# MLP hidden dimension cut into 128-row chunks, and the rotation's matrix-exponential set-up moved to later points in the first attention turns

A Trainium2 kernel in raw Bass, reviewed for correctness before it was run.

## The reference

~~~python
import numpy as np
import jax
import jax.numpy as jnp
def _softmax(x, axis=-1):
    return jax.nn.softmax(x, axis=axis)
def _gelu(x):
    return jax.nn.gelu(x, approximate=True)
def _silu(x):
    return jax.nn.silu(x)
def _sigmoid(x):
    return jax.nn.sigmoid(x)
def _layernorm(x, axis=-1, eps=1e-05):
    m = jnp.mean(x, axis=axis, keepdims=True)
    v = jnp.var(x, axis=axis, keepdims=True)
    return (x - m) / jnp.sqrt(v + eps)
def _scatter_add(tgt, idx, src, axis=0):
    return tgt.at[idx].add(src)
def _segment_sum(src, seg, n):
    return jax.ops.segment_sum(src, seg, n)
kernel_name = 'mk_cond_seq_d2_seqx_r8_bf2983'
def setup_inputs(seed: int=0):
    np.random.seed(seed)
    _w = jnp.asarray
    def _rec_inputs():
        import jax
        import jax.numpy as jnp
        _rk = jax.random.key(seed)
        x = 1.648e-05 + 1 * jax.random.normal(jax.random.fold_in(_rk, 1), (8, 256, 144), jnp.float32)
        _lenS = 256 - jax.random.randint(jax.random.fold_in(_rk, 7), (8,), 0, max(1, 256 // 4) + 1, jnp.int32)
        _lenS2 = 256 - jax.random.randint(jax.random.fold_in(_rk, 8), (8,), 0, max(1, 256 // 4) + 1, jnp.int32)
        cond_1152 = 0.00914911 + 1.00357 * jax.random.normal(jax.random.fold_in(_rk, 11), (8, 144), jnp.float32)
        return (x, cond_1152)
    x, cond_1152 = _rec_inputs()
    def _L0_cond_setup():
        import jax, jax.numpy as jnp
        import numpy as np
        B, L, C = (8, 128, 144)
        H = 16
        D = C // H
        FF = int(C * 4.0)
        EPS = 1e-06
        def _layernorm(x):
            mu = jnp.mean(x, axis=-1, keepdims=True)
            var = jnp.mean(jnp.square(x - mu), axis=-1, keepdims=True)
            return (x - mu) * jax.lax.rsqrt(var + EPS)
        def _modulate(x, shift, scale):
            return x * (1.0 + scale) + shift
        def _attention(h, W_qkv, b_qkv, W_proj, b_proj):
            b, l, c = h.shape
            qkv = h @ W_qkv + b_qkv
            qkv = qkv.reshape(b, l, 3, H, D)
            q, k, v = (qkv[:, :, 0], qkv[:, :, 1], qkv[:, :, 2])
            scale = D ** (-0.5)
            scores = jnp.einsum('blhd,bmhd->bhlm', q * scale, k)
            attn = jax.nn.softmax(scores, axis=-1)
            o = jnp.einsum('bhlm,bmhd->blhd', attn, v).reshape(b, l, c)
            return o @ W_proj + b_proj
        key = jax.random.key(seed)
        ks = jax.random.split(key, 12)
        s = 0.02
        return {'x': jax.random.normal(ks[0], (B, L, C), jnp.float32), 'c': jax.random.normal(ks[1], (B, 1, C), jnp.float32), 'W_qkv': jax.random.normal(ks[2], (C, 3 * C), jnp.float32) * s, 'b_qkv': jnp.zeros((3 * C,), jnp.float32), 'W_proj': jax.random.normal(ks[3], (C, C), jnp.float32) * s, 'b_proj': jnp.zeros((C,), jnp.float32), 'W_fc1': jax.random.normal(ks[4], (C, FF), jnp.float32) * s, 'b_fc1': jnp.zeros((FF,), jnp.float32), 'W_fc2': jax.random.normal(ks[5], (FF, C), jnp.float32) * s, 'b_fc2': jnp.zeros((C,), jnp.float32), 'W_ada': jax.random.normal(ks[6], (C, 6 * C), jnp.float32) * s, 'b_ada': jnp.zeros((6 * C,), jnp.float32)}
    _L0_cond_all = _L0_cond_setup()
    _L0_cond_in = {k: v for k, v in _L0_cond_all.items() if k in ('W_qkv', 'b_qkv', 'W_proj', 'b_proj', 'W_fc1', 'b_fc1', 'W_fc2', 'b_fc2', 'W_ada', 'b_ada')}
    del _L0_cond_all
    def _L1_cond_setup():
        import jax, jax.numpy as jnp
        import numpy as np
        from jax.scipy.linalg import expm
        N, D, COND_DIM = (144, 64, 144)
        B, T = (16, 128)
        def _rotation(cond, W, b):
            v = jax.nn.silu(cond) @ W.T + b
            iu, ju = jnp.triu_indices(D, k=1)
            A = jnp.zeros((cond.shape[0], D, D), dtype=v.dtype)
            A = A.at[:, iu, ju].set(v).at[:, ju, iu].set(-v)
            return expm(A)
        key = jax.random.key(seed)
        k1, k2, k3, k4, k5 = jax.random.split(key, 5)
        x = jax.random.normal(k1, (B, T, N), dtype=jnp.float32)
        cond = jax.random.normal(k2, (B, COND_DIM), dtype=jnp.float32)
        P = jax.random.normal(k3, (N, D), dtype=jnp.float32)
        n_skew = D * (D - 1) // 2
        bound = 1.0 / np.sqrt(COND_DIM)
        W = jax.random.uniform(k4, (n_skew, COND_DIM), minval=-bound, maxval=bound, dtype=jnp.float32)
        b = jax.random.uniform(k5, (n_skew,), minval=-bound, maxval=bound, dtype=jnp.float32)
        return {'x': x, 'cond': cond, 'P': P, 'W': W, 'b': b}
    _L1_cond_all = _L1_cond_setup()
    _L1_cond_in = {k: v for k, v in _L1_cond_all.items() if k in ('P', 'W', 'b')}
    del _L1_cond_all
    return {'x': x, 'cond_1152': cond_1152, 'L0_cond_W_qkv': _L0_cond_in['W_qkv'], 'L0_cond_b_qkv': _L0_cond_in['b_qkv'], 'L0_cond_W_proj': _L0_cond_in['W_proj'], 'L0_cond_b_proj': _L0_cond_in['b_proj'], 'L0_cond_W_fc1': _L0_cond_in['W_fc1'], 'L0_cond_b_fc1': _L0_cond_in['b_fc1'], 'L0_cond_W_fc2': _L0_cond_in['W_fc2'], 'L0_cond_b_fc2': _L0_cond_in['b_fc2'], 'L0_cond_W_ada': _L0_cond_in['W_ada'], 'L0_cond_b_ada': _L0_cond_in['b_ada'], 'L1_cond_P': _L1_cond_in['P'], 'L1_cond_W': _L1_cond_in['W'], 'L1_cond_b': _L1_cond_in['b']}
def reference(x, cond_1152, L0_cond_W_qkv, L0_cond_b_qkv, L0_cond_W_proj, L0_cond_b_proj, L0_cond_W_fc1, L0_cond_b_fc1, L0_cond_W_fc2, L0_cond_b_fc2, L0_cond_W_ada, L0_cond_b_ada, L1_cond_P, L1_cond_W, L1_cond_b):
    import jax
    import jax.numpy as jnp
    def _L0_cond_ref(x, c, W_qkv, b_qkv, W_proj, b_proj, W_fc1, b_fc1, W_fc2, b_fc2, W_ada, b_ada):
        import jax, jax.numpy as jnp
        import numpy as np
        B, L, C = (8, 128, 144)
        H = 16
        D = C // H
        FF = int(C * 4.0)
        EPS = 1e-06
        def _layernorm(x):
            mu = jnp.mean(x, axis=-1, keepdims=True)
            var = jnp.mean(jnp.square(x - mu), axis=-1, keepdims=True)
            return (x - mu) * jax.lax.rsqrt(var + EPS)
        def _modulate(x, shift, scale):
            return x * (1.0 + scale) + shift
        def _attention(h, W_qkv, b_qkv, W_proj, b_proj):
            b, l, c = h.shape
            qkv = h @ W_qkv + b_qkv
            qkv = qkv.reshape(b, l, 3, H, D)
            q, k, v = (qkv[:, :, 0], qkv[:, :, 1], qkv[:, :, 2])
            scale = D ** (-0.5)
            scores = jnp.einsum('blhd,bmhd->bhlm', q * scale, k)
            attn = jax.nn.softmax(scores, axis=-1)
            o = jnp.einsum('bhlm,bmhd->blhd', attn, v).reshape(b, l, c)
            return o @ W_proj + b_proj
        ada = jax.nn.silu(c) @ W_ada + b_ada
        shift_msa, scale_msa, gate_msa, shift_mlp, scale_mlp, gate_mlp = jnp.split(ada, 6, axis=-1)
        h = _modulate(_layernorm(x), shift_msa, scale_msa)
        x = x + gate_msa * _attention(h, W_qkv, b_qkv, W_proj, b_proj)
        h = _modulate(_layernorm(x), shift_mlp, scale_mlp)
        mlp = jax.nn.gelu(h @ W_fc1 + b_fc1, approximate=True) @ W_fc2 + b_fc2
        x = x + gate_mlp * mlp
        return x
    def _L1_cond_ref(x, cond, P, W, b):
        import jax, jax.numpy as jnp
        import numpy as np
        from jax.scipy.linalg import expm
        N, D, COND_DIM = (144, 64, 144)
        B, T = (16, 128)
        def _rotation(cond, W, b):
            v = jax.nn.silu(cond) @ W.T + b
            iu, ju = jnp.triu_indices(D, k=1)
            A = jnp.zeros((cond.shape[0], D, D), dtype=v.dtype)
            A = A.at[:, iu, ju].set(v).at[:, ju, iu].set(-v)
            return expm(A)
        U, _ = jnp.linalg.qr(P)
        R = _rotation(cond, W, b)
        z = jnp.einsum('btn,nd->btd', x, U)
        z_rot = jnp.einsum('btd,bde->bte', z, R)
        x_rot = x + jnp.einsum('btd,nd->btn', z_rot - z, U)
        return x_rot
    x = _L0_cond_ref(x, cond_1152[:, None, :], L0_cond_W_qkv, L0_cond_b_qkv, L0_cond_W_proj, L0_cond_b_proj, L0_cond_W_fc1, L0_cond_b_fc1, L0_cond_W_fc2, L0_cond_b_fc2, L0_cond_W_ada, L0_cond_b_ada)
    x = _L1_cond_ref(x, cond_1152, L1_cond_P, L1_cond_W, L1_cond_b)
    return x
_drawn_inputs = setup_inputs
def setup_inputs(seed=0):
    import zlib
    import numpy as np
    out = dict(_drawn_inputs(seed))
    spreads = {'L0_cond_b_qkv': (0.0, 0.8),
     'L0_cond_b_proj': (0.0, 0.503),
     'L0_cond_b_fc1': (0.0, 0.8),
     'L0_cond_b_fc2': (0.0, 0.49),
     'L0_cond_b_ada': (0.0, 0.503)}
    factors = {'L0_cond_W_qkv': 8.0,
     'L0_cond_W_proj': 8.0,
     'L0_cond_W_fc1': 5.329,
     'L0_cond_W_fc2': 4.932,
     'L0_cond_W_ada': 2.719}
    for name, (base, spread) in spreads.items():
        noise = np.random.default_rng([zlib.crc32(name.encode()), seed]).standard_normal(out[name].shape)
        drawn = base * np.exp(spread * noise) if base else spread * noise
        out[name] = jnp.asarray(drawn.astype(out[name].dtype))
    for name, factor in factors.items():
        out[name] = (out[name] * factor).astype(out[name].dtype)
    return out
~~~

## The kernel before

This version passed the check below.

Parts that the change does not touch are left out, as marked.

~~~python
from contextlib import ExitStack
import concourse.bass as bass
from concourse import mybir
F32 = mybir.dt.float32
BF16 = mybir.dt.bfloat16
ACT = mybir.ActivationFunctionType
ALU = mybir.AluOpType
AX = mybir.AxisListType
def cond_seq_program(nc, x, cond, w_qkv, b_qkv, w_proj, b_proj, w_fc1, b_fc1, w_fc2, b_fc2,
                     w_ada, b_ada, p_mat, w_rot, b_rot, out):
    B, L, C = x.shape
    H = 16
    D = C // H
    FF = w_fc1.shape[1]
    R = p_mat.shape[1]
    NV = w_rot.shape[0]
    LT = L // 128
    NT = B * LT
    CB = C - 128
    QC = 96
    NQ = 2 * C // QC
    FC = FF // 96
    G = H // 4
    SR = 6 * CB + 3
    KS = 96
    ATT_SCALE = float(D) ** -0.5
    ATT_EPS = 1e-6
    SQUARINGS = 14
    BP = B // 2
    VR = 16
    VP = NV // VR
    Q_RUNS = [(0, 0, 1, 3), (3, 1, 1, 2), (5, 2, 1, 1)]
    K_RUNS = [(5, 0, 1, 1), (3, 0, 2, 1), (0, 0, 3, 1)]
    ctx = ExitStack()
    with ctx:
        def sb(name, shape, dt=F32):
            return ctx.enter_context(nc.sbuf_tensor(name, shape, dt))
        def pb(name, shape, dt=F32):
            return ctx.enter_context(nc.psum_tensor(name, shape, dt))
        def sem(name):
            return ctx.enter_context(nc.semaphore(name))
        scr_ada = nc.dram_tensor("scr_ada", [B, 6 * C], F32, kind="Internal").ap()
        scr_v = nc.dram_tensor("scr_v", [B, NV], F32, kind="Internal").ap()
        scr_qk = nc.dram_tensor("scr_qk", [3, 2 * C, L], BF16, kind="Internal").ap()
# ... lines 45 to 49 left out
        wqk_a = sb("wqk_a", [128, 2 * C])
        wqkv_r = sb("wqkv_r", [SR, 3 * C], BF16)
        wfc1_r = sb("wfc1_r", [SR, FF], BF16)
        wqk_r = sb("wqk_r", [SR, 2 * C], BF16)
        wpart = sb("wpart", [CB + 1, 3, 3 * C + FF], BF16)
        wp_a = sb("wp_a", [128, C])
        wp_b = sb("wp_b", [CB + 1, C])
        wfc1_a = sb("wfc1_a", [128, FF])
        wfc1_b = sb("wfc1_b", [CB + 1, FF])
        wfc2 = sb("wfc2", [97, FC, C])
        wada_a = sb("wada_a", [128, 6 * C])
        wada_b = sb("wada_b", [CB + 1, 6 * C])
        pa = sb("pa", [128, R])
        pbm = sb("pbm", [CB, R])
        wr = sb("wr", [VP, VR, C])
        wrT_a = sb("wrT_a", [128, NV])
        late = sb("late", [128, NV])
        wrT_b = late[0:CB + 1, :]
        csb = sb("csb", [B, C])
# ... lines 69 to 83 left out
        qq = sb("qq", [2 * R, BP, 2, 2 * R])
        wrest = qq[0:CB + 1, :, :, :].rearrange("p b t r -> p (b t r)")[:, 0:3 * C + FF]
        ef = sb("ef", [2 * R, BP, 2, 2 * R])
        efs = sb("efs", [R, B, R])
# ... lines 88 to 133 left out
        nmb = sb("nmb", [128, LT, 2, H], BF16)
        nmT = sb("nmT", [2 * H, L], BF16)
        pex = sb("pex", [128, 4, 4, L])
        oT = sb("oT", [128, G, L])
        rden = sb("rden", [128, LT, H])
        otok = sb("otok", [128, LT, C + 1])
        oTa = sb("oTa", [128, L])
        oTb = sb("oTb", [CB + 1, L])
        res = sb("res", [128, LT, C])
        gT = pex[0:97, :, :, :].rearrange("p a b l -> p (a b) l")[:, 0:12, :].rearrange("p (s c) l -> p s c l", s=2)
        x2Ta = late[:, 0:L]
        x2Tb = late[0:CB, L:2 * L]
        zT = late[0:R, 2 * L:3 * L]
        x2c, osb = (late[:, at:at + 2 * LT * C].rearrange("p (s t c) -> p s t c", s=2, t=LT)
                    for at in (3 * L, 3 * L + 2 * LT * C))
        ps = [pb(f"ps{i}", [128, 512]) for i in range(2)]
        pst = [pb(f"pst{i}", [128, 4, L]) for i in range(2)]
        m6 = pb("m6", [128, 512])
        m7 = pb("m7", [128, 512])
        misc = {6: m6, 7: m7}
        S = {}
# ... lines 155 to 158 left out
        A_STAGES = {"X": 0, "P": 0, "S": 0, "M": 1, "F": 2, "N": 2}
        A_USES = {6: [("sq00", "S"), ("hT", "N"), ("sq01", "S"), ("qk01", "F"), ("nmT", "M"), ("tt0", "P"), ("oc", "P")],
                  7: [("oT0", "X"), ("oT1", "X"), ("oT2", "X"), ("oT3", "X"), ("qk2", "F"), ("tt1", "P"), ("proj", "P")]}
        A_FIRST, A_LAST = -2, B - 1
        B_STAGES = {"R": -2, "D": 0, "U": 1, "N": 2}
        B_USES = {6: [("x2T", "R"), ("w", "R"), ("hT", "N")], 7: [("z", "R"), ("fc2", "D")]}
        B_FIRST, B_LAST = -2, B + 1
        class Shared:
# ... lines 167 to 173 left out
            def claim(self, pe, name, b):
                bank, k = self.at(name, b)
                if not (isinstance(k, int) and k == 0):
                    pe.wait_ge(s(f"bank{bank}_drained"), k)
                return misc[bank]
# ... lines 179 to 195 left out
        UA = Shared(A_STAGES, A_USES, A_FIRST, {6: 0, 7: 0})
        UB = Shared(B_STAGES, B_USES, B_FIRST, {bank: (A_LAST - A_FIRST + 1) * len(names) for bank, names in A_USES.items()})
        def real(b):
            return not isinstance(b, int) or 0 <= b < B
        def squares(t):
            return not isinstance(t, int) or 0 <= t < SQUARINGS // 2
        def later(b):
            return not isinstance(b, int) or b > 0
        def run(eng, first, last, lo, hi, turn):
            for t in range(first, lo):
# ... lines 206 to 211 left out
        UNROLLED = 4
# ... lines 213 to 222 left out
        A_TURNS = (A_FIRST, A_LAST, 1, 5)
        B_TURNS = (B_FIRST, B_LAST, 2, 6)
# ... lines 225 to 228 left out
        ROTATED = [(0, 3, pst[1][0:R, 0:2, :].rearrange("p a l -> p (a l)")),
                   (3, 3, pst[1][0:R, 2:4, :].rearrange("p a l -> p (a l)")),
                   (6, B - 6, ps[1][0:R, :])]
        @block.sync
        def _(sp):
# ... lines 234 to 245 left out
            sp.dma_start(wqkv_a[:, :], w_qkv[0:128, :]).then_inc(s("wqkv_loaded"), 16)
            sp.dma_start(wqkv_b[0:CB, :], w_qkv[128:C, :]).then_inc(s("wqkv_loaded"), 16)
            sp.dma_start(wqkv_b[CB:CB + 1, :], b_qkv.rearrange("(a n) -> a n", a=1)).then_inc(s("wqkv_loaded"), 16)
            sp.dma_start(wp_a[:, :], w_proj[0:128, :]).then_inc(s("wp_loaded"), 16)
            sp.dma_start(wp_b[0:CB, :], w_proj[128:C, :]).then_inc(s("wp_loaded"), 16)
            sp.dma_start(wp_b[CB:CB + 1, :], b_proj.rearrange("(a n) -> a n", a=1)).then_inc(s("wp_loaded"), 16)
            sp.dma_start(wfc1_a[:, :], w_fc1[0:128, :]).then_inc(s("mlp_loaded"), 16)
            sp.dma_start(wfc1_b[0:CB, :], w_fc1[128:C, :]).then_inc(s("mlp_loaded"), 16)
            sp.dma_start(wfc1_b[CB:CB + 1, :], b_fc1.rearrange("(a n) -> a n", a=1)).then_inc(s("mlp_loaded"), 16)
            sp.dma_start(wfc2[0:96, :, :], w_fc2.rearrange("(c p) n -> p c n", p=96)).then_inc(s("mlp_loaded"), 16)
            sp.dma_start(wfc2[96:97, FC - 1, :], b_fc2.rearrange("(a n) -> a n", a=1)).then_inc(s("mlp_loaded"), 16)
            sp.wait_ge(s("ada_ready"), 2)
            sp.dma_start(scr_ada, ada[:, :]).then_inc(s("ada_written"), 16)
            sp.wait_ge(s("ada_written"), 16)
            for i, at in enumerate((2, 5)):
                sp.dma_start(gates[:, i, :, :], scr_ada[:, at * C:at * C + C].partition_broadcast(128)).then_inc(s("gates_loaded"), 16)
            sp.wait_ge(s("v_ready"), 4)
            sp.wait_ge(s("up_zeroed"), 1)
            sp.dma_start(scr_v, vsb).then_inc(s("v_written"), 16)
            sp.wait_ge(s("v_written"), 16)
# ... lines 266 to 271 left out
            sp.wait_ge(s("wpart_ready"), 6)
            for dst, at, n in ((wqkv_r, 0, 3 * C), (wfc1_r, 3 * C, FF)):
                for i, part in enumerate((0, 1, 2, 0, 1, 0)):
                    sp.dma_start(dst[CB * i:CB * i + CB, :], wpart[0:CB, part, at:at + n]).then_inc(s("wstack_loaded"), 16)
                sp.dma_start(dst[6 * CB:SR, :], wpart[CB:CB + 1, :, at:at + n]).then_inc(s("wstack_loaded"), 16)
            def modulation(b, slot, at, n):
                if later(n):
                    sp.wait_ge(s("ms_loaded"), n * 16)
                    settled(sp, "sp")
                if not isinstance(n, int) or n >= 2:
                    sp.wait_ge(s("h_step"), n * 5 - 5)
                settled(sp, "sp")
                sp.dma_start(ms[:, slot, :], scr_ada[bass.ds(b, 1), at:at + 2 * C].rearrange("a n -> (a n)").partition_broadcast(128)
                             ).then_inc(s("ms_loaded"), 16)
            def turn_a(t, par):
# ... lines 287 to 334 left out
        def _(pool):
            def zero_then_select(t, view, pattern, base, fill, name):
                nc.gpsimd.memset(t, 0.0).then_inc(s(name), 1)
                pool.wait_ge(s(name), 1)
                nc.gpsimd.affine_select(out=view, in_=view, compare_op=ALU.not_equal, fill=fill, base=base,
                                        pattern=pattern, channel_multiplier=1).then_inc(s(name), 1)
# ... lines 341 to 345 left out
            for i in range(2):
                zero_then_select(ew[:, i, :], ew[:, i, :], [[-1, R]], -1, 1.0, f"ew{i}_ready")
                pool.wait_ge(s(f"ew{i}_ready"), 2)
                nc.gpsimd.memset(ew[0:1, i, R - 1:R], 1.0).then_inc(s(f"ew{i}_ready"), 1)
            nc.gpsimd.memset(sgn[:, :], -1.0).then_inc(s("signs_set_up"), 1)
# ... lines 351 to 355 left out
            nc.gpsimd.memset(ks[0:KS, :, :, :], 0.0).then_inc(s("stacks_zeroed"), 1)
            pool.wait_ge(s("stacks_zeroed"), 2)
            nc.gpsimd.memset(ks[KS:128, :, :, :], 1.0).then_inc(s("stacks_zeroed"), 1)
            pool.wait_ge(s("stacks_zeroed"), 3)
            nc.gpsimd.memset(ve[:, :, :, :, :], 0.0).then_inc(s("ve_zeroed"), 1)
            pool.wait_ge(s("ve_zeroed"), 1)
            nc.gpsimd.memset(ve[:, :, :, :, D:D + 1], 1.0).then_inc(s("ve_zeroed"), 1)
            pool.wait_ge(s("ident_ready"), 2)
            nc.gpsimd.tensor_copy(identb[:, :], ident[:, :]).then_inc(s("identb_ready"), 1)
            def by_channel(src, dst):
                for k in range(2):
                    nc.gpsimd.tensor_copy(dst[:, C * k:C * k + C].rearrange("p (d h) -> p d h", h=H),
                                          src[:, C * k:C * k + C].rearrange("p (h d) -> p d h", d=D)).then_inc(s("wqk_ready"), 1)
            pool.wait_ge(s("wqkv_loaded"), 48)
            pool.wait_ge(s("mlp_loaded"), 80)
            for n, (w, at, width) in enumerate(((wqkv_b, 0, 3 * C), (wfc1_b, 3 * C, FF))):
                cols = slice(at, at + width)
                nc.gpsimd.tensor_copy(wpart[:, 0, cols], w[:, :]).then_inc(s("wpart_ready"), 1)
                pool.wait_ge(s("wpart_ready"), 2 * n + 1)
                nc.gpsimd.tensor_tensor(wrest[:, cols], w[:, :], wpart[:, 0, cols], ALU.subtract).then_inc(s("wpart_ready"), 1)
            pool.wait_ge(s("wpart_ready"), 4)
            nc.gpsimd.tensor_copy(wpart[:, 1, :], wrest[:, :]).then_inc(s("wpart_ready"), 1)
            pool.wait_ge(s("wpart_ready"), 5)
            nc.gpsimd.tensor_tensor(wpart[:, 2, :], wrest[:, :], wpart[:, 1, :], ALU.subtract).then_inc(s("wpart_ready"), 1)
            by_channel(wqkv_a, wqk_a)
            pool.wait_ge(s("signs_set_up"), 2)
            pool.wait_ge(s("q_ready"), 2)
            with pool.Fori(0, R // 8) as i:
                for u in range(8):
                    done = i * 72 + 9 * u
                    def finished(ins):
                        ins.then_inc(s("sign_step"), 1)
                    def then(ins, k, fixed=False):
                        finished(ins)
                        pool.wait_ge(s("sign_step"), done + k)
                        if fixed:
                            settled(pool, "sign_step")
                    old, new = q1[:, u % 2, :], q1[:, 1 - u % 2, 0:R]
                    col = bass.ds(i * 8 + u, 1)
# ... lines 395 to 399 left out
                    nc.gpsimd.tensor_tensor(sgn[:, 3:4], old[:, 0:1], pm[:, col], ALU.mult).then_inc(s("sign_column"), 1)
                    pool.wait_ge(s("sign_step"), done + 5)
                    finished(nc.gpsimd.tensor_tensor(sgn[:, 4:5], sgn[:, 2:3], sgn[:, 0:1], ALU.pow))
                    pool.wait_ge(s("sign_step"), done + 6)
                    pool.wait_ge(s("sign_column"), i * 8 + u + 1)
                    then(nc.gpsimd.tensor_tensor(sgn[:, 5:6], sgn[:, 3:4], sgn[:, 4:5], ALU.mult), 7)
                    then(nc.gpsimd.tensor_tensor(q1u[:, :], q1r[:, 1:R + 1], sgn[:, 5:6].to_broadcast([R, R]), ALU.mult), 8)
                    then(nc.gpsimd.tensor_tensor(new, old[:, 1:R + 1], q1u[:, :], ALU.add), 9)
        @block.scalar
        def _(act):
# ... lines 410 to 412 left out
            def siluT():
                act.wait_ge(s("siluT_filled"), 1)
                nc.scalar.copy(siluT_a[:, :], ps[0][:, 0:B]).then_inc(s("siluT_ready"), 1)
                nc.scalar.copy(siluT_b[:, :], ps[0][0:CB + 1, B:2 * B]).then_inc(s("siluT_ready"), 1)
            def conditioning():
                act.wait_ge(s("ada_filled"), 1)
                for i in range(4):
                    n = 6 * C // 4
                    nc.scalar.copy(ada[:, n * i:n * i + n], ps[1][32 * i:32 * i + B, 0:n]).then_inc(s("ada_copied"), 1)
            def wrT(i, a):
                def copy():
                    name, dst, bank, k = ("wrTa", wrT_a, misc[6 + i % 2], 128) if a else ("wrTb", wrT_b, ps[i % 2], CB)
                    act.wait_ge(s(f"{name}_filled"), i + 1)
                    nc.scalar.copy(dst[0:k, :].rearrange("k (p r) -> k r p", r=VR)[:, 4 * i:4 * i + 4, :],
# ... lines 427 to 446 left out
            nc.scalar.activation(qn[:, 1:2], qn[:, 0:1], ACT.Sqrt).then_inc(s("qn_root"), 1)
            def evac_hT(u, b, slot):
                m = u.await_fill(act, "hT", b)
                if u is UA and (not isinstance(b, int) or b >= 2):
# ... lines 451 to 455 left out
            def turn_a(t, par):
# ... lines 457 to 499 left out
                if real(t + 2):
                    act.wait_ge(s("values_filled"), t + 3)
                    if real(t):
                        UA.await_drain(act, "oT3", t)
                    nc.scalar.copy(ve[:, par, :, :, 0:D], values_psum.rearrange("p (t h d) -> p t h d", t=LT, d=D)).then_inc(s("values_used"), 1)
                if real(t):
                    m = UA.await_fill(act, "oc", t)
# ... lines 507 to 516 left out
            def turn_b(t, par):
# ... lines 518 to 520 left out
                    UB.drained(nc.scalar.copy(x2Tb[:, :], m[0:CB, L:2 * L]), "x2T")
                    m = UB.await_fill(act, "z", t - 2)
                    UB.drained(nc.scalar.copy(zT[:, :], m[0:R, 0:L]), "z")
                if real(t + 1):
                    b = t + 1
                    act.wait_ge(s("fc1_filled"), b + 1)
                    slot = (par + 1) % 2
                    if not isinstance(b, int) or b >= 2:
                        UB.await_drain(act, "fc2", b - 2)
                    nc.scalar.activation(gT[0:96, slot, 0:4, :], pst[slot][0:96, :, :], ACT.Gelu_apprx_tanh)
                    nc.scalar.activation(gT[0:96, slot, 4:6, :], ps[slot][0:96, :].rearrange("p (c l) -> p c l", c=2),
                                         ACT.Gelu_apprx_tanh).then_inc(s("gelu_done"), 1)
                if real(t + 2):
                    evac_hT(UB, t + 2, par)
            run(act, *B_TURNS, turn_b)
        @block.vector
        def _(dve):
            steps = [0]
            def then(ins, name="dve_step"):
                steps[0] += 1
                ins.then_inc(s("dve_step"), 1)
# ... lines 542 to 611 left out
            nc.vector.tensor_scalar(q1[:, 0, 0:R], qa[0:R, :], 0.5, None, ALU.mult).then_inc(s("q_ready"), 1)
            def scaled_matrix():
                dve.wait_ge(s("up_loaded"), 16 * (R - 1))
                dve.wait_ge(s("ub_zeroed"), 1)
# ... lines 616 to 620 left out
                for i in range(2):
                    nc.vector.tensor_scalar(aa[:, :, i, :], q0[:, :, :], (-1.0) ** i * 2.0 ** -SQUARINGS, None, ALU.mult).then_inc(s("aa_ready"), 1)
            def polynomial():
                dve.wait_ge(s("a2_filled"), 1)
                dve.wait_ge(s("aa_ready"), 2)
# ... lines 626 to 649 left out
            def rotated_basis():
# ... lines 651 to 659 left out
                for e in range(2):
                    half = slice(R * e, R * e + R)
                    nc.vector.tensor_tensor(efs[:, BP * e:BP * e + BP, :], ef[half, :, 1, half], ss[half, :].unsqueeze(1).to_broadcast([R, BP, R]),
                                            ALU.mult).then_inc(s("efs_ready"), 1)
# ... lines 664 to 666 left out
            def wide(v):
                return v.unsqueeze(1).to_broadcast([128, LT, C])
            def modulate(n, slot, u, b):
                dve.wait_ge(s("normed"), n + 1)
                dve.wait_ge(s("ms_loaded"), n * 16 + 16)
                nc.vector.tensor_tensor(hs[:, :, :], hb[:, :, :], wide(ms[:, slot, C:2 * C]), ALU.mult).then_inc(s("scaled"), 1)
                dve.wait_ge(s("scaled"), n + 1)
                if later(b):
                    u.await_drain(dve, "hT", b - 1)
                nc.vector.tensor_tensor(h[:, :, :], hs[:, :, :], wide(ms[:, slot, 0:C]), ALU.add).then_inc(s("h_step"), 1)
                rem = h[:, :, 128:C]
                def stacked(first, count):
# ... lines 679 to 700 left out
                                               gates[:, which, bass.ds(b, 1), :].to_broadcast([128, LT, C]), ALU.mult)
            def turn_a(t, par):
                def maxima(us):
                    for u in us:
                        if real(t + 1):
                            k, lt = u // 2, u % 2
                            dve.wait_ge(s("max_filled"), (t + 1) * 16 + u + 1)
                            nc.vector.tensor_reduce(nm[:, lt, 2 * k:2 * k + 2], ps[u % 2][:, :].rearrange("p (h l) -> p h l", h=2),
                                                    AX.X, ALU.max, negate=True).then_inc(s("max_done"), 1)
                if isinstance(t, int) and t in (-2, -1):
                    (scaled_matrix if t == -2 else polynomial)()
                if isinstance(t, int) and t == A_LAST:
                    dve.wait_ge(s("x1_ready"), B)
                    tile_statistics(range(NT - LT))
                    tile_aggregates(range(NT - LT), 2 * NT + NT - LT)
                squared(0, 0, t)
                if real(t + 2):
                    normalise(t + 2, t + 2)
                    modulate(t + 2, par, UA, t + 2)
                maxima(range(0, 8))
# ... lines 721 to 728 left out
                squared(1, 0, t)
                if real(t):
                    for lt in range(LT):
                        m = UA.await_fill(dve, f"tt{lt}", t)
                        mh = m[:, :].rearrange("p (h e) -> p h e", e=32)
                        nc.vector.reciprocal(rden[:, lt, :], mh[:, :, D]).then_inc(s("rden_ready"), 1)
                        dve.wait_ge(s("rden_ready"), t * LT + lt + 1)
                        UA.drained(nc.vector.tensor_tensor(otok[:, lt, 0:C].rearrange("p (h d) -> p h d", d=D), mh[:, :, 0:D],
                                                           rden[:, lt, :].unsqueeze(2).to_broadcast([128, H, D]), ALU.mult), f"tt{lt}")
                if real(t + 2):
                    b = t + 2
                    UA.await_drain(dve, "qk2", b)
                    nc.vector.tensor_tensor(qkr[:, :, :], qk32[:, :, :], parts[:, 0, :, :], ALU.subtract).then_inc(s("rest_ready"), 1)
                    dve.wait_ge(s("rest_ready"), b + 1)
                    if later(b):
                        dve.wait_ge(s("part1_written"), b * 16)
                    nc.vector.tensor_copy(parts[:, 1, :, :], qkr[:, :, :]).then_inc(s("mid_ready"), 1)
                    dve.wait_ge(s("mid_ready"), b + 1)
                    if later(b):
                        dve.wait_ge(s("part2_written"), b * 16)
                    nc.vector.tensor_tensor(parts[:, 2, :, :], qkr[:, :, :], parts[:, 1, :, :], ALU.subtract).then_inc(s("low_ready"), 1)
                squared(1, 1, t)
                if real(t):
                    m = UA.await_fill(dve, "proj", t)
                    dve.wait_ge(s("x1_ready"), t + 1)
                    UA.drained(gated(m, t, 0), "proj")
                    UA.await_drain(dve, "proj", t)
                    xb = xin[:, bass.ds(t * LT, LT), :]
                    nc.vector.tensor_tensor(xb, xb, res[:, :, :], ALU.add).then_inc(s("x1_ready"), 1)
                if isinstance(t, int) and t == -1:
                    exponential_of_scaled()
            dve.sem_inc(s("x1_ready"), 1)
            dve.wait_ge(s("gates_loaded"), 32)
            dve.wait_ge(s("ve_zeroed"), 2)
            dve.wait_ge(s("h_one"), 2)
            run(dve, *A_TURNS, turn_a)
            dve.wait_ge(s("x1_ready"), B + 1)
            tile_statistics(range(NT - LT, NT))
            tile_aggregates(range(NT - LT, NT), 4 * NT - LT)
            variance(2)
            deviation(2)
            nc.vector.memset(gT[96:97, :, FC - 1, :], 1.0).then_inc(s("gT_one"), 1)
            def turn_b(t, par):
                if real(t + 2):
                    normalise(t + 2, t + 2 + B)
                    modulate(t + 2 + B, par, UB, t + 2)
                if real(t - 2):
                    b = t - 2
                    m = UB.await_fill(dve, "w", b)
                    dve.wait_ge(s("out_written"), b * 16 + 16)
                    nc.vector.tensor_tensor(osb[:, par, :, :], m[:, 0:LT * C].rearrange("p (t c) -> p t c", t=LT),
# ... lines 780 to 782 left out
                if real(t):
# ... lines 784 to 786 left out
                    nc.vector.tensor_tensor(x2c[:, par, :, :], xin[:, bass.ds(t * LT, LT), :], res[:, :, :], ALU.add).then_inc(s("x2_ready"), 1)
                if isinstance(t, int) and t == 1:
                    rotated_basis()
            run(dve, *B_TURNS, turn_b)
        @block.tensor
        def _(pe):
# ... lines 793 to 801 left out
            def siluT():
                pe.wait_ge(s("ones_ready"), 1)
                pe.wait_ge(s("silu_ready"), 1)
                tr(ps[0][:, 0:B], silu[:, 0:128], ident[0:B, 0:B])
                tr(ps[0][0:CB + 1, B:2 * B], silu[:, 128:C + 1], ident[0:B, 0:B]).then_inc(s("siluT_filled"), 1)
            def quarters(bank, weights, n, part):
                a, w = (siluT_a, siluT_b)[part], weights[part]
# ... lines 809 to 811 left out
            def conditioning(part):
                if part == 0:
                    pe.wait_ge(s("siluT_ready"), 2)
                    pe.wait_ge(s("wada_loaded"), 48)
                last = quarters(ps[1], (wada_a, wada_b), 6 * C // 4, part)
                if part == 1:
                    last.then_inc(s("ada_filled"), 1)
            def wrT(i, a):
                def transposes():
# ... lines 821 to 823 left out
                    if i >= 2:
                        pe.wait_ge(s("wrTa_ready" if a else "wrTb_ready"), i - 1)
                    bank, lo, hi = (misc[6 + i % 2], 0, 128) if a else (ps[i % 2], 128, C)
                    for r in range(4):
                        last = tr(bank[0:hi - lo, VP * r:VP * r + VP], wr[:, 4 * i + r, lo:hi], ident[0:VP, 0:VP])
                    last.then_inc(s("wrTa_filled" if a else "wrTb_filled"), 1)
                return transposes
            def entries(part):
# ... lines 832 to 849 left out
            eliminations(pe, eliminate, between)
            pe.wait_ge(s("inv_step"), R + 1)
            tr(pst[1][0:R, 0, 0:R], gm[:, R + 1:2 * R + 1], ident[0:R, 0:R]).then_inc(s("linvT_filled"), 1)
            pe.wait_ge(s("linvT_ready"), 1)
            mm(pst[0][0:R, 0, 0:C], linvT[:, :], pT[:, :], start=True, stop=True).then_inc(s("qtu_filled"), 1)
            pe.wait_ge(s("qt_ready"), 1)
            tr(pst[1][:, 0, 0:R], qt[0:R, 0:128], ident[0:R, 0:R])
            tr(pst[1][0:CB, 0, R:2 * R], qt[0:R, 128:C], ident[0:R, 0:R]).then_inc(s("q_filled"), 1)
            def transpose_upper():
                pe.wait_ge(s("ub_ready"), 2)
                for p in range(BP):
                    last = tr(blocks(pst[0])[:, p, :], ub[:, p, :], ident[:, :])
                last.then_inc(s("upT_filled"), 1)
            def square_matrix():
                pe.wait_ge(s("aa_ready"), 2)
                for p in range(BP):
                    last = mm(blocks(pst[1])[:, p, :], aa[:, p, 1, :], aa[:, p, 0, :], start=True, stop=True)
                last.then_inc(s("a2_filled"), 1)
            def times_square():
                pe.wait_ge(s("qq_ready"), 2)
                pe.wait_ge(s("values_used"), 2)
                o = pst[0][:, :, :].rearrange("p a (e n) -> p a e n", e=2)
                for p in range(BP):
# ... lines 873 to 903 left out
            def turn_a(t, par):
                def use(name, b, make):
                    if real(b):
                        make(b)
                    else:
                        UA.skip(pe, name, b)
                def qk(name, chunks):
                    def make(b):
                        UA.await_drain(pe, "hT", b)
                        m = UA.claim(pe, name, b)
                        for c in chunks:
                            cols = slice(QC * c, QC * c + QC)
                            last = project(m[0:QC, (c % 2) * L:(c % 2) * L + L], wqk_a[:, cols], wqk_r[:, cols],
# ... lines 917 to 962 left out
                def scores(g):
                    if not real(t):
                        return
                    if g == 0:
                        pe.wait_ge(s("shift_loaded"), t * 16 + 16)
                        if real(t + 1):
                            pe.wait_ge(s("values_used"), t + 2)
                        if not later(t):
                            pe.wait_ge(s("ef_ready"), 1)
# ... lines 972 to 978 left out
                def weighted(g):
                    def make(b):
                        m = UA.claim(pe, f"oT{g}", b)
                        for mt in range(LT):
                            pe.wait_ge(s("exp_done"), b * 8 + 2 * g + mt + 3)
                            for j in range(4):
                                last = mm(m[32 * j:32 * j + 32, 0:L], ve[:, par, mt, 4 * g + j, :], pex[:, (2 * g + mt) % 4, j, :],
                                          start=(mt == 0), stop=(mt == LT - 1))
                        UA.filled(last, f"oT{g}")
# ... lines 988 to 994 left out
                def square(level, i):
# ... lines 996 to 999 left out
                    if level == 1:
                        UA.await_drain(pe, f"sq0{i}", t)
                        pe.wait_ge(s("max_done"), (t + 1) * 16 + 17 + i)
                        m = ps[i]
                    else:
                        if later(t):
                            pe.wait_ge(s(f"sq1{i}_drained"), t)
                        else:
                            pe.wait_ge(s("ef_ready"), 1)
                        m = UA.claim(pe, f"sq0{i}", t)
                    o = m[:, :].rearrange("p (b e n) -> p b e n", b=2, e=2)
                    for b in range(2):
                        for e in range(2):
                            last = mm(o[:, b, e, :], ef[:, 2 * i + b, 1 - e, :], ef[:, 2 * i + b, e, :], start=True, stop=True)
                    if level == 0:
                        UA.filled(last, f"sq0{i}")
                    else:
                        last.then_inc(s(f"sq1{i}_filled"), 1)
                def next_hT(b):
                    transpose_h(UA, b, b)
                if isinstance(t, int) and t == -2:
                    transpose_upper()
                scores(0)
                square(0, 0)
                scores(1)
                weighted(0)
                scores(2)
                weighted(1)
                use("hT", t + 2, next_hT)
                max_scores(range(0, 4))
                scores(3)
                max_scores(range(4, 6))
                weighted(2)
                max_scores(range(6, 8))
                square(0, 1)
                max_scores(range(8, 10))
                weighted(3)
                max_scores(range(10, 12))
                qk("qk01", (0, 1))
                max_scores(range(12, 14))
                qk("qk2", (2,))
                max_scores(range(14, 16))
                square(1, 0)
                use("nmT", t + 1, shift)
                square(1, 1)
                by_token(0)
                by_token(1)
                if real(t + 2):
                    values(t + 2)
                use("oc", t, channels)
                use("proj", t, projection)
                if isinstance(t, int) and t in (-2, -1):
                    (square_matrix if t == -2 else times_square)()
            run(pe, *A_TURNS, turn_a)
            pe.wait_ge(s("mlp_loaded"), 80)
            pe.wait_ge(s("gT_one"), 1)
            pe.wait_ge(s("exp_done"), 8 * B + 2)
            def turn_b(t, par):
                def use(name, b, make):
                    if real(b):
                        make(b)
                    else:
                        UB.skip(pe, name, b)
                def up_projection(chunks):
                    b, slot = t + 1, (par + 1) % 2
                    if not real(b):
                        return
                    if chunks[0] == 0:
                        UB.await_drain(pe, "hT", b)
                        if not isinstance(b, int) or b >= 2:
                            pe.wait_ge(s("gelu_done"), b - 1)
                    for c in chunks:
                        o = pst[slot][0:96, c, :] if c < 4 else ps[slot][0:96, L * (c - 4):L * (c - 4) + L]
                        cols = slice(96 * c, 96 * c + 96)
                        last = project(o, wfc1_a[:, cols], wfc1_r[:, cols], hTa[:, slot, :], hTr[:, slot, :])
                    if chunks[-1] == FC - 1:
                        last.then_inc(s("fc1_filled"), 1)
                def x2_channels(b):
                    pe.wait_ge(s("x2_ready"), b + 1)
                    m = UB.claim(pe, "x2T", b)
                    UB.filled(two_chunks(m, x2c[:, par, :, :]), "x2T")
                def down_projection(b):
                    pe.wait_ge(s("gelu_done"), b + 1)
                    m = UB.claim(pe, "fc2", b)
                    for lt in range(LT):
                        for c in range(FC):
                            k = 97 if c == FC - 1 else 96
                            last = mm(m[:, C * lt:C * lt + C], gT[0:k, par, c, 128 * lt:128 * lt + 128], wfc2[0:k, c, :],
                                      start=(c == 0), stop=(c == FC - 1))
                    UB.filled(last, "fc2")
                def coordinates(b):
                    UB.await_drain(pe, "x2T", b)
                    m = UB.claim(pe, "z", b)
                    UB.filled(project(m[0:R, 0:L], qa[:, :], qb[:, :], x2Ta[:, :], x2Tb[:, :]), "z")
                def rotation(b):
                    UB.await_drain(pe, "z", b)
                    m = UB.claim(pe, "w", b)
                    for lt in range(LT):
                        last = mm(m[:, C * lt:C * lt + C], zT[:, 128 * lt:128 * lt + 128],
                                  fq[:, bass.ds(b, 1), :].rearrange("p a n -> p (a n)"), start=True, stop=True)
                    UB.filled(last, "w")
                use("x2T", t - 2, x2_channels)
                up_projection(range(0, 3))
                use("z", t - 2, coordinates)
                up_projection(range(3, FC))
                use("w", t - 2, rotation)
                use("hT", t + 2, lambda b: transpose_h(UB, b, b + B))
                use("fc2", t, down_projection)
                if isinstance(t, int) and t == 1:
                    rotate_basis()
            run(pe, *B_TURNS, turn_b)
_INS = ['x', 'cond_1152', 'L0_cond_W_qkv', 'L0_cond_b_qkv', 'L0_cond_W_proj', 'L0_cond_b_proj', 'L0_cond_W_fc1',
        'L0_cond_b_fc1', 'L0_cond_W_fc2', 'L0_cond_b_fc2', 'L0_cond_W_ada', 'L0_cond_b_ada', 'L1_cond_P',
        'L1_cond_W', 'L1_cond_b']
_OUTS = [((8, 256, 144), 'float32')]
def kernel(**inputs):
# ... lines 1116 to 1121 left out
    for name in _INS:
        a = _np.ascontiguousarray(inputs[name])
        arrays[f"in_{name}_dram"] = a
        args.append(nc.dram_tensor(f"in_{name}_dram", a.shape, _mybir.dt.from_np(a.dtype), kind="ExternalInput").ap())
    for i, (shape, dtype) in enumerate(_OUTS):
        dt = _mybir.dt.from_np(_np.dtype(dtype))
        args.append(nc.dram_tensor(f"out_{i}_dram", shape, dt, kind="ExternalOutput").ap())
# ... lines 1129 to 1132 left out
~~~

## The change

The hidden dimension of 576 is cut into four chunks of 128 and one of 64 instead of six of 96. The up projection, the GELU and the down projection then need five chunks, and the fc2 bias rides as row 64 of the short chunk against a row of ones. The rotation's set-up leaves the start of turns -2 and -1: `transpose_upper`, `scaled_matrix` and `polynomial` go to the end or middle of those turns, and `square_matrix` goes from the end of turn -2 to the middle of turn -1. The first layer norms and projections then no longer queue behind it.

~~~diff
--- before.py
+++ after.py
@@ -18,9 +18,10 @@
     NT = B * LT
     CB = C - 128
     QC = 96
     NQ = 2 * C // QC
-    FC = FF // 96
+    FC = FF // 128
+    FL = FF - 128 * FC
     G = H // 4
     SR = 6 * CB + 3
     KS = 96
     ATT_SCALE = float(D) ** -0.5
@@ -55,9 +56,9 @@
         wp_a = sb("wp_a", [128, C])
         wp_b = sb("wp_b", [CB + 1, C])
         wfc1_a = sb("wfc1_a", [128, FF])
         wfc1_b = sb("wfc1_b", [CB + 1, FF])
-        wfc2 = sb("wfc2", [97, FC, C])
+        wfc2 = sb("wfc2", [128, FC + 1, C])
         wada_a = sb("wada_a", [128, 6 * C])
         wada_b = sb("wada_b", [CB + 1, 6 * C])
         pa = sb("pa", [128, R])
         pbm = sb("pbm", [CB, R])
@@ -139,9 +140,9 @@
         otok = sb("otok", [128, LT, C + 1])
         oTa = sb("oTa", [128, L])
         oTb = sb("oTb", [CB + 1, L])
         res = sb("res", [128, LT, C])
-        gT = pex[0:97, :, :, :].rearrange("p a b l -> p (a b) l")[:, 0:12, :].rearrange("p (s c) l -> p s c l", s=2)
+        gT = pex[:, :, :, :].rearrange("p a b l -> p (a b) l")[:, 0:2 * FC + 2, :].rearrange("p (s c) l -> p s c l", s=2)
         x2Ta = late[:, 0:L]
         x2Tb = late[0:CB, L:2 * L]
         zT = late[0:R, 2 * L:3 * L]
         x2c, osb = (late[:, at:at + 2 * LT * C].rearrange("p (s t c) -> p s t c", s=2, t=LT)
@@ -251,10 +252,11 @@
             sp.dma_start(wp_b[CB:CB + 1, :], b_proj.rearrange("(a n) -> a n", a=1)).then_inc(s("wp_loaded"), 16)
             sp.dma_start(wfc1_a[:, :], w_fc1[0:128, :]).then_inc(s("mlp_loaded"), 16)
             sp.dma_start(wfc1_b[0:CB, :], w_fc1[128:C, :]).then_inc(s("mlp_loaded"), 16)
             sp.dma_start(wfc1_b[CB:CB + 1, :], b_fc1.rearrange("(a n) -> a n", a=1)).then_inc(s("mlp_loaded"), 16)
-            sp.dma_start(wfc2[0:96, :, :], w_fc2.rearrange("(c p) n -> p c n", p=96)).then_inc(s("mlp_loaded"), 16)
-            sp.dma_start(wfc2[96:97, FC - 1, :], b_fc2.rearrange("(a n) -> a n", a=1)).then_inc(s("mlp_loaded"), 16)
+            sp.dma_start(wfc2[:, 0:FC, :], w_fc2[0:128 * FC, :].rearrange("(c p) n -> p c n", p=128)).then_inc(s("mlp_loaded"), 16)
+            sp.dma_start(wfc2[0:FL, FC, :], w_fc2[128 * FC:FF, :]).then_inc(s("mlp_loaded"), 16)
+            sp.dma_start(wfc2[FL:FL + 1, FC, :], b_fc2.rearrange("(a n) -> a n", a=1)).then_inc(s("mlp_loaded"), 16)
             sp.wait_ge(s("ada_ready"), 2)
             sp.dma_start(scr_ada, ada[:, :]).then_inc(s("ada_written"), 16)
             sp.wait_ge(s("ada_written"), 16)
             for i, at in enumerate((2, 5)):
@@ -366,9 +368,9 @@
                 for k in range(2):
                     nc.gpsimd.tensor_copy(dst[:, C * k:C * k + C].rearrange("p (d h) -> p d h", h=H),
                                           src[:, C * k:C * k + C].rearrange("p (h d) -> p d h", d=D)).then_inc(s("wqk_ready"), 1)
             pool.wait_ge(s("wqkv_loaded"), 48)
-            pool.wait_ge(s("mlp_loaded"), 80)
+            pool.wait_ge(s("mlp_loaded"), 96)
             for n, (w, at, width) in enumerate(((wqkv_b, 0, 3 * C), (wfc1_b, 3 * C, FF))):
                 cols = slice(at, at + width)
                 nc.gpsimd.tensor_copy(wpart[:, 0, cols], w[:, :]).then_inc(s("wpart_ready"), 1)
                 pool.wait_ge(s("wpart_ready"), 2 * n + 1)
@@ -526,11 +528,10 @@
                     act.wait_ge(s("fc1_filled"), b + 1)
                     slot = (par + 1) % 2
                     if not isinstance(b, int) or b >= 2:
                         UB.await_drain(act, "fc2", b - 2)
-                    nc.scalar.activation(gT[0:96, slot, 0:4, :], pst[slot][0:96, :, :], ACT.Gelu_apprx_tanh)
-                    nc.scalar.activation(gT[0:96, slot, 4:6, :], ps[slot][0:96, :].rearrange("p (c l) -> p c l", c=2),
-                                         ACT.Gelu_apprx_tanh).then_inc(s("gelu_done"), 1)
+                    nc.scalar.activation(gT[:, slot, 0:FC, :], pst[slot][:, :, :], ACT.Gelu_apprx_tanh)
+                    nc.scalar.activation(gT[0:FL, slot, FC, :], ps[slot][0:FL, 0:L], ACT.Gelu_apprx_tanh).then_inc(s("gelu_done"), 1)
                 if real(t + 2):
                     evac_hT(UB, t + 2, par)
             run(act, *B_TURNS, turn_b)
         @block.vector
@@ -706,10 +707,8 @@
                             k, lt = u // 2, u % 2
                             dve.wait_ge(s("max_filled"), (t + 1) * 16 + u + 1)
                             nc.vector.tensor_reduce(nm[:, lt, 2 * k:2 * k + 2], ps[u % 2][:, :].rearrange("p (h l) -> p h l", h=2),
                                                     AX.X, ALU.max, negate=True).then_inc(s("max_done"), 1)
-                if isinstance(t, int) and t in (-2, -1):
-                    (scaled_matrix if t == -2 else polynomial)()
                 if isinstance(t, int) and t == A_LAST:
                     dve.wait_ge(s("x1_ready"), B)
                     tile_statistics(range(NT - LT))
                     tile_aggregates(range(NT - LT), 2 * NT + NT - LT)
@@ -734,8 +733,10 @@
                         nc.vector.reciprocal(rden[:, lt, :], mh[:, :, D]).then_inc(s("rden_ready"), 1)
                         dve.wait_ge(s("rden_ready"), t * LT + lt + 1)
                         UA.drained(nc.vector.tensor_tensor(otok[:, lt, 0:C].rearrange("p (h d) -> p h d", d=D), mh[:, :, 0:D],
                                                            rden[:, lt, :].unsqueeze(2).to_broadcast([128, H, D]), ALU.mult), f"tt{lt}")
+                if isinstance(t, int) and t == -1:
+                    polynomial()
                 if real(t + 2):
                     b = t + 2
                     UA.await_drain(dve, "qk2", b)
                     nc.vector.tensor_tensor(qkr[:, :, :], qk32[:, :, :], parts[:, 0, :, :], ALU.subtract).then_inc(s("rest_ready"), 1)
@@ -754,8 +755,10 @@
                     UA.drained(gated(m, t, 0), "proj")
                     UA.await_drain(dve, "proj", t)
                     xb = xin[:, bass.ds(t * LT, LT), :]
                     nc.vector.tensor_tensor(xb, xb, res[:, :, :], ALU.add).then_inc(s("x1_ready"), 1)
+                if isinstance(t, int) and t == -2:
+                    scaled_matrix()
                 if isinstance(t, int) and t == -1:
                     exponential_of_scaled()
             dve.sem_inc(s("x1_ready"), 1)
             dve.wait_ge(s("gates_loaded"), 32)
@@ -766,9 +769,9 @@
             tile_statistics(range(NT - LT, NT))
             tile_aggregates(range(NT - LT, NT), 4 * NT - LT)
             variance(2)
             deviation(2)
-            nc.vector.memset(gT[96:97, :, FC - 1, :], 1.0).then_inc(s("gT_one"), 1)
+            nc.vector.memset(gT[FL:FL + 1, :, FC, :], 1.0).then_inc(s("gT_one"), 1)
             def turn_b(t, par):
                 if real(t + 2):
                     normalise(t + 2, t + 2 + B)
                     modulate(t + 2 + B, par, UB, t + 2)
@@ -855,8 +858,9 @@
             pe.wait_ge(s("qt_ready"), 1)
             tr(pst[1][:, 0, 0:R], qt[0:R, 0:128], ident[0:R, 0:R])
             tr(pst[1][0:CB, 0, R:2 * R], qt[0:R, 128:C], ident[0:R, 0:R]).then_inc(s("q_filled"), 1)
             def transpose_upper():
+                pe.wait_ge(s("values_used"), 1)
                 pe.wait_ge(s("ub_ready"), 2)
                 for p in range(BP):
                     last = tr(blocks(pst[0])[:, p, :], ub[:, p, :], ident[:, :])
                 last.then_inc(s("upT_filled"), 1)
@@ -1016,10 +1020,8 @@
                     else:
                         last.then_inc(s(f"sq1{i}_filled"), 1)
                 def next_hT(b):
                     transpose_h(UA, b, b)
-                if isinstance(t, int) and t == -2:
-                    transpose_upper()
                 scores(0)
                 square(0, 0)
                 scores(1)
                 weighted(0)
@@ -1038,8 +1040,10 @@
                 qk("qk01", (0, 1))
                 max_scores(range(12, 14))
                 qk("qk2", (2,))
                 max_scores(range(14, 16))
+                if isinstance(t, int) and t == -1:
+                    square_matrix()
                 square(1, 0)
                 use("nmT", t + 1, shift)
                 square(1, 1)
                 by_token(0)
@@ -1048,11 +1052,11 @@
                     values(t + 2)
                 use("oc", t, channels)
                 use("proj", t, projection)
                 if isinstance(t, int) and t in (-2, -1):
-                    (square_matrix if t == -2 else times_square)()
+                    (transpose_upper if t == -2 else times_square)()
             run(pe, *A_TURNS, turn_a)
-            pe.wait_ge(s("mlp_loaded"), 80)
+            pe.wait_ge(s("mlp_loaded"), 96)
             pe.wait_ge(s("gT_one"), 1)
             pe.wait_ge(s("exp_done"), 8 * B + 2)
             def turn_b(t, par):
                 def use(name, b, make):
@@ -1068,12 +1072,12 @@
                         UB.await_drain(pe, "hT", b)
                         if not isinstance(b, int) or b >= 2:
                             pe.wait_ge(s("gelu_done"), b - 1)
                     for c in chunks:
-                        o = pst[slot][0:96, c, :] if c < 4 else ps[slot][0:96, L * (c - 4):L * (c - 4) + L]
-                        cols = slice(96 * c, 96 * c + 96)
+                        o = pst[slot][:, c, :] if c < FC else ps[slot][0:FL, 0:L]
+                        cols = slice(128 * c, min(128 * c + 128, FF))
                         last = project(o, wfc1_a[:, cols], wfc1_r[:, cols], hTa[:, slot, :], hTr[:, slot, :])
-                    if chunks[-1] == FC - 1:
+                    if chunks[-1] == FC:
                         last.then_inc(s("fc1_filled"), 1)
                 def x2_channels(b):
                     pe.wait_ge(s("x2_ready"), b + 1)
                     m = UB.claim(pe, "x2T", b)
@@ -1081,12 +1085,12 @@
                 def down_projection(b):
                     pe.wait_ge(s("gelu_done"), b + 1)
                     m = UB.claim(pe, "fc2", b)
                     for lt in range(LT):
-                        for c in range(FC):
-                            k = 97 if c == FC - 1 else 96
+                        for c in range(FC + 1):
+                            k = 128 if c < FC else FL + 1
                             last = mm(m[:, C * lt:C * lt + C], gT[0:k, par, c, 128 * lt:128 * lt + 128], wfc2[0:k, c, :],
-                                      start=(c == 0), stop=(c == FC - 1))
+                                      start=(c == 0), stop=(c == FC))
                     UB.filled(last, "fc2")
                 def coordinates(b):
                     UB.await_drain(pe, "x2T", b)
                     m = UB.claim(pe, "z", b)
@@ -1100,9 +1104,9 @@
                     UB.filled(last, "w")
                 use("x2T", t - 2, x2_channels)
                 up_projection(range(0, 3))
                 use("z", t - 2, coordinates)
-                up_projection(range(3, FC))
+                up_projection(range(3, FC + 1))
                 use("w", t - 2, rotation)
                 use("hT", t + 2, lambda b: transpose_h(UB, b, b + B))
                 use("fc2", t, down_projection)
                 if isinstance(t, int) and t == 1:
~~~

## The check

The check is the build for the chip, then a run in the instruction-level simulator with its race detector on. The run must end, and the outputs must be finite and agree with the reference within bounds. The ways it can end:

A. it passes
B. a data race: two accesses to the same memory (SBUF, PSUM or DRAM) that nothing orders, a PSUM bank conflict among them
C. a semaphore race: a wait that different increments can meet, or an increment or clear that is not ordered with a wait and can change what the wait sees
D. deadlock or hang: instructions wait on each other for ever, whether the build finds the cycle, the simulator stops, or the run times out
E. NaN or inf turns up in an output or on the way
F. wrong values: finite, but they differ from the reference by more than the check allows
G. a read of memory that was never written or still holds another tile's data, or an access out of bounds
H. the build refuses the kernel: no space, an operand or instruction that the hardware rules do not allow, or a check of the builder such as low-precision accumulation
I. the chip stops the program with an error

## The review, before the run

Sizes: FF = 576 gives FC = 4 and FL = 64, so five chunks. C = 144, L = 256, R = 64.

**wfc2 and its semaphore.** The loads fill `wfc2[:, 0:4]` from rows 0–511, `wfc2[0:64, 4]` from rows 512–575, and the bias in row 64. The last chunk reads k = 65 rows, all written. `mlp_loaded` now has six DMAs, 96 in all, and both visible waits ask for 96, the full total.

**gT.** It takes 2·FC+2 = 10 of the 16 L-wide tiles of `pex`, viewed as (2, 5). GELU writes tiles 0–3 and 5–8 on 128 partitions, and tiles 4 and 9 on partitions 0–63. The ones row is partition 64 of tiles 4 and 9, a legal start partition that GELU never overwrites.
- The memset follows `x1_ready >= B + 1`, which follows the last projection and so the last `pex` read.
- PE waits for `gT_one` before turn B.
- ACT's first gT write waits for `fc1_filled`, issued after all attention matmuls.
- Slot reuse is held by `UB.await_drain(act, "fc2", b - 2)`.

**Up projection.** Chunks 0–3 use `pst[slot][:, c, :]`, 1 KiB each and two to a bank, as before. Chunk 4 uses `ps[slot][0:64, 0:256]`, and its weight columns stop at `min(…, FF)`. The calls cover range(0,3) and range(3,5), and `chunks[-1] == FC` fires once per batch. GELU reads exactly what was written: M = 128 for `pst`, M = 64 for `ps`. PSUM reuse waits for `gelu_done >= b - 1`. Partitions 96–127 of `pst` are newly used, but `exp_done >= 8 * B + 2` closes the attention reads first. `rotate_basis` still touches only partitions 0–63 of banks that were already shared.

**Down projection.** `start` is at c = 0 and `stop` at c = 4. The output per `lt` is 144 columns, so one bank holds both.

**pst[0] in turns -2 and -1.** `times_square` writes pst[0] after `values_used >= 2`, which implies that the values live there.
- `transpose_upper` now follows `values(0)`. The new `values_used >= 1` orders it after ACT's copy; there is one increment per turn, so 1 means batch 0.
- DVE reads the transpose in `scaled_matrix`, then produces `aa`.
- `values(1)` is the next pst[0] writer. PE has already passed `aa_ready >= 2` in `square_matrix`, so that read is closed.

**pst[1].** `square_matrix` fills it in turn -1 and `polynomial` reads it. The next writer is attention scores at t = 0, behind `ef_ready`. The old version wrote pst[1] right after `values(0)` without a values wait, so values are not there.

**Cycles.**
- End of turn -2: PE waits for `ub_ready`, which DVE should raise inside `scaled_matrix` after its batch-0 split. That split waits only for the qk2 drain, which PE has already fed. DVE then waits for `upT_filled`.
- Turn -1: `square_matrix` needs only `aa_ready` from turn -2, and comes after `max_scores(range(14, 16))`. DVE should finish its maxima before `polynomial`; the `max_done` wait in `square(1, i)` fits that order.
- `polynomial` needs `a2_filled`. The DVE split of batch 1 behind it needs qk2, which PE issued before `square_matrix`. `times_square` needs `qq_ready` from `polynomial`.
- No edge points backwards.

**qq over wrest.** `polynomial` now writes `qq` later, and pool's reads of `wrest` finished before the stacked weights that batch 0 already used.

**Numerics.** Only the summation grouping changes.

**Least trusted place.** The later uses of `ub`, `q0` and `aa`, whose declarations are left out. An alias with a buffer used in turn -2 or -1 could become a race if nothing orders the two uses. Nothing visible suggests one: the aliases shown are `late`, `gT` and `wrest`.

Chances: A 86%, B 5%, C 1%, D 3%, E 1%, F 1%, G 1%, H 2%, I 0%.

Forecast: A

## The result

The version passed the check.

## Which parts matter

Each of these was run through the same check:

- the change without its part at lines 143 to 370 (from `gT = pex[0:97, :, :, :].rearrange("p a b l -> p (a b) l")[:, 0:12, :].`) of the kernel before: was refused by the build ("AssertionError: in_.size() = 82944, out.size() = 69120 in_.shape = (96, 6, 144), out.shape = (96, 5, 144) /   line 1132, in kernel: cond_seq_program(nc, *args) /   line 233, in cond_seq_program: @block.sync")
- the change without its part at lines 758 to 859 (from `if isinstance(t, int) and t == -1:`) of the kernel before: deadlocked ("DeadlockException: Deadlock detected! / simulate(): machine quiescent with 27 timeline(s) still parked — deadlock: /   core 0 I-1194: parked on SemWait { wait: SyncWait { sync_type: semaphore, id: 165, ant_name: Some("bank6_filled"), wait_mode: sem_ge_imm, wait_value: Some(9), wait_reg: None }, receive_overhead_ns: 8 }")
- the change without its part at lines 1072 to 1104 (from `o = pst[slot][0:96, c, :] if c < 4 else ps[slot][0:96, L * (c - 4):L *`) of the kernel before: gave wrong values ("output 0 (8, 256, 144): relative error 5.581e-01 (under 2e-2 is asked for); farthest at (2, 177, 88): -7.524774551391602 for 3.4036169052124023")

## Why

Three groups of numbers and orders had to agree: the five-chunk layout, the semaphore totals, and the exponential's new places in turns -2 and -1.

**Chunk geometry.** FF = 576 gives FC = 4 and FL = 64. The up projection covers `range(0, 3)` and `range(3, FC + 1)`. Its columns are `slice(128 * c, min(128 * c + 128, FF))`, and `if chunks[-1] == FC:` releases GELU once per batch.

GELU reads what was written: all of `pst[slot]`, and `ps[slot][0:FL, 0:L]`. The down projection takes k = 128 four times, then k = 65 with the bias row.

One run left the PE part in its old form while FC was 4. Its lines then compute 4 × 96 = 384 hidden columns and pair them with weights loaded in blocks of 128. They also never reach chunk 4, where the bias now sits. `chunks[-1] == FC - 1` still fires at c = 3, so nothing hangs. The run gave wrong values, relative error 5.581e-01.

**Loads.** Six DMAs raise `mlp_loaded` to 96, and both changed waits ask for 96, the full total. The run without the part at lines 143 to 370 stopped in the build, because the old load gives (96, 6, 144) to a (96, 5, 144) slice. That refusal says nothing about the `gT` view or pool's wait, which sit in the same part. A wait left at 80 could let a consumer start with one or more loads still in flight; not run.

**Ones row.** The memset writes `gT[FL:FL + 1, :, FC, :]`, and GELU's short chunk stops at `gT[0:FL, slot, FC, :]`. PE waits for `gT_one`. A short-chunk GELU over all partitions would overwrite the ones; not run.

**pst[0].** `times_square` already waited for `values_used` before writing pst[0], which indicates that the values live there. `transpose_upper` now comes after `values(0)`, and `pe.wait_ge(s("values_used"), 1)` holds it behind ACT's copy.

The next visible writer, `values(1)`, comes after `square_matrix`, whose `aa_ready` wait follows DVE's use of the transpose. Dropping the new wait alone should let PE write over values still being copied; not run.

**Order of the set-up.**
- In PE's code, `transpose_upper` ends turn -2. The hT transposes of batch 1 follow in turn -1, then `square_matrix`, then `times_square`.
- In DVE's code, `scaled_matrix` ends turn -2, and `polynomial` comes in turn -1 after the maxima.
- In the code shown, each producer can be reached before its consumer's wait, and the passing run found no cycle.

The run without the part at lines 758 to 859 never calls `scaled_matrix`, and it deadlocked with a wait on `bank6_filled` at 9. Bank 6 has seven uses a turn, so turn -2 takes 1 to 7, and in turn -1 `sq00` is 8 and `hT` is 9. The visible reader of that use is ACT's `evac_hT`, so ACT was very likely in turn -1, waiting for batch 1's transposes.

On PE those transposes stand after `transpose_upper`, which waits for `ub_ready`. The count fits PE being held there: ACT waits for PE, and PE for a signal that the missing `scaled_matrix` would have led to. The line that raises `ub_ready` is left out, so this last step is inferred.

**Not settled.** That part also carried the ones row and the `values_used` wait, so neither was tested alone. Moving the calls singly was not run. The declarations of `ub`, `q0` and `aa` are left out; the passing run found no race over them.

## On a chip

No run on a chip is shown. The Trainium skill's PSUM page says that two engines in one bank and quadrant at once raise a collision error and can corrupt data, so the orders around `pst` and `ps` must also hold under the chip's timing. Its page on ScalarE activation tables says that GELU there is a fitted piecewise cubic; nothing shown measures the error against the reference on a chip.

## The review in hindsight

The forecast of A was right. Two steps decided it. The first was counting the five chunks through loads, projection, GELU and down projection, including that "`chunks[-1] == FC` fires once per batch". The second was laying the moved set-up calls out in each engine's code order and concluding that "No edge points backwards". The runs with a part left out fail where those two arguments would break: the old chunk loop gives wrong values, and a missing `scaled_matrix` deadlocks.

The review also found why `values_used >= 1` is needed, by noticing that `times_square` already waited for the values before writing pst[0].

One supporting remark is loose. For turn -1 it cites the `max_done` wait in `square(1, i)`, but `squares(t)` is true only from t = 0, so that wait very likely plays no part there. The order it supports holds without it, since `square_matrix` follows `max_scores(range(14, 16))` in PE's code and `polynomial` follows DVE's maxima.

It marked `ub_ready` as something DVE "should raise" and named the unseen declarations as the least trusted place, which is fair for lines that are left out.

## What to carry to other kernels

When a chunk size changes, follow the new count through every load, loop bound, `start`/`stop` flag, release condition and bias row. In the run above that kept the old loop, the semaphore still fired and only the values were wrong. When a call moves to another point of a software pipeline, check its producers and consumers on the other engines with it, so that each producer can be reached before its consumer's wait: the set-up without `scaled_matrix` deadlocked, and the wait that the message shows is on another bank's semaphore. Check also whose data now occupies the PSUM that the moved call writes, and that a wait covers its last reader.
